# A change to a kernel

A Trainium2 kernel in raw Bass. Each change is traced through the code before it is run; then its result is given, and at the end why.

## The inputs

From the reference program:

~~~python
kernel_name = 'mk_vit_tower_cls_d1_tok_img512_r4_8c1fb7'
~~~

The reference program's inputs, by name, type and shape:

~~~text
x: float32 [32, 1, 128, 128]
cls_tok: float32 [1, 1, 128]
L0_tok_W1_w: float32 [128, 256]
L0_tok_W1_b: float32 [128]
L0_tok_W1_sw: float32 [128, 256]
L0_tok_W1_sb: float32 [128]
L0_tok_W2_w: float32 [128, 256]
L0_tok_W2_b: float32 [128]
L0_tok_W2_sw: float32 [128, 256]
L0_tok_W2_sb: float32 [128]
L0_tok_W3_w: float32 [128, 128]
L0_tok_W3_b: float32 [128]
L0_tok_eps_in1: float32 [256]
L0_tok_eps_out1: float32 [128]
L0_tok_eps_in2: float32 [256]
L0_tok_eps_out2: float32 [128]
L0_attn_Wq: float32 [128, 128]
L0_attn_bq: float32 [128]
L0_attn_Wk: float32 [128, 128]
L0_attn_bk: float32 [128]
L0_attn_Wv: float32 [128, 128]
L0_attn_bv: float32 [128]
L0_attn_Wo: float32 [128, 128]
L0_attn_bo: float32 [128]
L0_attn_rel_k: float32 [137, 16]
L0_attn_rel_v: float32 [137, 16]
L0_ffn_Wr: float32 [8, 128]
L0_ffn_br: float32 [8]
L0_ffn_W1: float32 [8, 128, 256]
L0_ffn_b1: float32 [8, 256]
L0_ffn_W2: float32 [8, 256, 128]
L0_ffn_b2: float32 [8, 128]
~~~

## The kernel

This version passes the check below. Parts that the changes do not touch are left out, as marked.

~~~python
from contextlib import ExitStack
import numpy as np
import concourse.bass as bass
from concourse import mybir
ALU = mybir.AluOpType
ACT = mybir.ActivationFunctionType
AX_X = mybir.AxisListType.X
F32 = mybir.dt.float32
F32R = mybir.dt.float32r
P = 128
IMG = 32
NPATCH = 64
PAIRS = IMG // 2
TOK = IMG * NPATCH
C = 128
PIX = 256
H, HD = 8, 16
PJ = H // 2
HALF = P // 2
QC = NPATCH + 1
# ... lines 21 to 29 left out
NT = PAIRS + 1
FB = ALL // 5
GROUPS = [range(4 * g, min(4 * g + 4, NT)) for g in range(5)]
LAST = [range(16, 17), range(0, 4), range(4, 8), range(8, 12), range(12, 14), range(14, 16)]
AHEAD = 4
K_ID, K_PE, K_E8, K_VM, K_E8T = 0, 128, 256, 384, 512
K_PM, K_HP, K_KP, K_PR, K_PRIO = 640, 644, 646, 648, 664
K_ALL = 672
V_B1, V_SB1, V_EO1, V_B2, V_SB2, V_EO2, V_BQ, V_BK, V_BV, V_FB1 = 0, 1, 2, 3, 4, 5, 6, 7, 8, 9
NVEC = V_FB1 + E * FH // P
M_W3, M_WR, M_RK, M_RV, M_XC = 0, 128, 136, 265, 330
# ... lines 41 to 46 stand in the diff
def constants():
    p = np.arange(P)[:, None]
    c = np.arange(P)[None, :]
    k = np.zeros((P, K_ALL), np.float32)
    k[:, K_ID:K_ID + P] = p == c
    pos = np.arange(NPATCH, dtype=np.float32)[:, None]
    div = np.exp(np.arange(0, C, 2, dtype=np.float32) * np.float32(-np.log(10000.0) / C))
    ang = pos * div
    pe = np.stack([np.sin(ang), np.cos(ang)], axis=-1).reshape(NPATCH, C)
    k[:, K_PE:K_PE + C] = np.concatenate([pe, pe], axis=0)
    k[:, K_E8:K_E8 + P] = p // HD == c % H
    k[:, K_VM:K_VM + P] = p % 2 == (c // HD) % 2
    k[:, K_E8T:K_E8T + P] = p % H == c // HD
    k[:, K_PM:K_PM + 2] = (p // 32) % 2 == np.arange(2)
    k[:, K_HP:K_HP + 2] = (p // HD) % 2 == np.arange(2)
    k[:, K_KP:K_KP + 2] = p // NPATCH == np.arange(2)
    k[:, K_PR:K_PR + PAIRS] = p // H == np.arange(PAIRS)
    k[:, K_PRIO:K_PRIO + E] = E - np.arange(E)[None, :]
    return k
def vit_kernel(nc, consts, x, cls_tok, W1_w, W1_b, W1_sw, W1_sb, W2_w, W2_b, W2_sw, W2_sb, W3_w, W3_b,
               eps_in1, eps_out1, eps_in2, eps_out2, Wq, bq, Wk, bk, Wv, bv, Wo, bo, rel_k, rel_v,
               Wr, br, fW1, fb1, fW2, fb2, out):
    with ExitStack() as ctx:
        def sb(name, cols, parts=P):
            return ctx.enter_context(nc.sbuf_tensor(name, [parts, cols], F32))
# ... lines 72 to 74 left out
        bank = [banks[:, 512 * i:512 * (i + 1)] for i in range(8)]
        kc = sb("kc", K_ALL)
        ident = kc[:, K_ID:K_ID + P]
        region_c = sb("region_c", PJ * IMG * QC)
        PT = region_c[:, :].rearrange("p (j b q) -> p j b q", j=PJ, b=IMG)
# ... lines 80 to 83 left out
        HB = region_d[:, :].rearrange("p (u s t) -> p u s t", u=2, s=2)
        pc_rep = region_d[:, 2 * TOK + 64:2 * TOK + 576].rearrange("p (u h d) -> p u h d", u=4, h=H)
        wprep = region_d[:, 0:1024].rearrange("p (w i) -> p w i", w=4)
        ei = region_d[:, 1024:1536]
        ei_root = region_d[:, 1536:2048]
        ei_sign = region_d[:, 2048:2560]
        wn = region_d[:, 2560:3072].rearrange("p (w i) -> p w i", w=2)
        rvd = region_d[:, 3072:3072 + QC * HD].rearrange("p (q d) -> p q d", q=QC)
        QT = sb("QT", ALL)
        xn2T = QT
        KT = sb("KT", NT * P)
# ... lines 95 to 105 stand in the diff
        OTc = OT[:, TOK:ALL]
        vbd = sb("vbd", IMG * C)
        VBD = vbd[:, :].rearrange("p (b c) -> p b c", b=IMG)
        RVBD = sb("RVBD", QC * 32)
        RV = RVBD[:, :].rearrange("p (q s d) -> p q s d", q=QC, s=2)
        stb = sb("stb", 1024)
        ST = [stb[:, 0:512], stb[:, 512:1024]]
        tmpx = sb("tmpx", 8 * QC)
        misc = sb("misc", M_ALL)
        W3T = misc[:, M_W3:M_W3 + C]
# ... lines 116 to 130 left out
        rel_rows = sb("rel_rows", 3 * C)
# ... lines 132 to 139 left out
        nb = sb("nb", 4)
        stats = sb("stats", NT * 6)
        mv = sb("mv", NT * 2)
        ve = sb("ve", NT)
        rstd = sb("rstd", NT)
        nmr = sb("nmr", NT)
        mhalf = sb("mhalf", 4)
        clsv = sb("clsv", 8)
        kcq = sb("kcq", NPATCH)
        vcq = sb("vcq", NPATCH)
# ... lines 150 to 156 stand in the diff
        ntop = sb("ntop", 4 * H)
# ... lines 158 to 164 stand in the diff
        combT = vbd[:, 0:5 * P]
        combP = vbd[:, 5 * P:10 * P]
        comb = combP.rearrange("p (t e) -> p t e", e=32)
        early = ExitStack()
        region_a = early.enter_context(nc.sbuf_tensor("region_a", [P, 8192], F32))
        xraw = region_a[:, 0:4096].rearrange("p (s n) -> p s n", s=2)
        xperm = region_a[:, 4096:8192]
        A2 = region_a[:, :].rearrange("p (j b q) -> p j b q", j=PJ, b=IMG)
        region_b = early.enter_context(nc.sbuf_tensor("region_b", [P, 4096], F32))
        xT = region_b[:, :].rearrange("p (r t) -> p r t", r=2)
        KM = region_b[:, :].rearrange("p (t s) -> p t s", s=2)
        early.close()
        w1_sb = sb("w1_sb", E * FH)
        w2_all = sb("w2_all", E * 2 * C)
        w2_sb = w2_all[:, :].rearrange("p (e s d) -> p e s d", e=E, s=2)
        w1_hi, w1_lo, x_hi, x_lo = (ctx.enter_context(nc.sbuf_tensor(n, [P, w], F32R)) for n, w in (
            ("w1_hi", E * FH), ("w1_lo", E * FH), ("x_hi", ALL), ("x_lo", ALL)))
        names = """d_const d_rows d_bias d_w1 d_w2 d_x0 d_x1 d_x2 d_small d_rel d_rvd d_attn d_ffn d_fw1 d_out d_out2 w1hi_ok w1_split
        xlo_ok xloD_ok xhi_ok vec_ps vecs_ok eo_act ei_act wn_ok wnT_ps wnT_okA wnT_ok cls_n misc_ps misc_ok nb_ok d_w0
# ... lines 184 to 190 stand in the diff
        S = {n: sem(n) for n in names}
        def chain(eng, name):
            n = [0]
            def link(ins):
                n[0] += 1
                ins.then_inc(S[name], 1)
                eng.wait_ge(S[name], n[0])
            return link
        UNITS = [(e, blk, s) for blk in range(5) for e in range(2) for s in range(2)]
        UNITS += [(e, blk, s) for e in range(2, E) for blk in range(5) for s in range(2)]
# ... lines 201 to 211 left out
            return AHEAD + 2 + c
        def out_done(u):
            return u + 1 if u < AHEAD else u - 1
        def out_bank(u):
            return 4 + u % 4
        def a2_bank(i, g):
            return (2, 4, 0, 2, 0, 2, 0, 2)[i] + g
        def group(p):
            return p // 2 if p < PAIRS - 2 else p - 7
        def closes(p):
# ... lines 222 to 229 stand in the diff
        @block.sync
        def _(sp_):
            xv = x.rearrange("(s b) o (i r) w -> s (b o i) (r w)", s=2, i=8)
            for half in range(2):
                sp_.dma_start(xraw[:, 0, half * 1024:(half + 1) * 1024],
                              xv[0, :, half * 1024:(half + 1) * 1024]).then_inc(S[f"d_x{half}"], 16)
            for r, b in ((V_EO1, eps_out1), (V_EO2, eps_out2), (V_B1, W1_b), (V_SB1, W1_sb), (V_B2, W2_b),
                         (V_SB2, W2_sb)):
                sp_.dma_start(rows[r:r + 1, :], b.unsqueeze(0)).then_inc(S["d_rows"], 16)
            for i, w in enumerate((W2_w, W2_sw)):
# ... lines 240 to 243 left out
            for par in range(2):
                src = bass.AP(tensor=rel_v.tensor, offset=rel_v.offset + 5 * HD, ap=[[HD, NPATCH], [1, QC * HD]])
                sp_.dma_start(region_d[NPATCH * par:NPATCH * par + NPATCH, 3072:3072 + QC * HD], src).then_inc(S["d_rvd"], 16)
# ... lines 247 to 249 left out
            sp_.wait_ge(S["st_ok"], 5)
# ... lines 251 to 253 left out
            sp_.wait_ge(S["st_ok"], 10)
            for f in range(4):
                sp_.dma_start(h0v[32 * f:32 * f + 32, :, :], oq[f]).then_inc(S["d_h0q"], 16)
            sp_.wait_ge(S["st_ok"], PAIRS)
# ... lines 258 to 260 left out
            for g, tiles in enumerate(LAST[1:], 1):
                sp_.wait_ge(S["acc_ok"], out_done(out_expert(E - 1, g)))
                tt = slice(tiles[0], tiles[-1] + 1)
# ... lines 264 to 267 left out
        def _(pool):
# ... lines 269 to 271 left out
            for r, b in ((V_BQ, bq), (V_BK, bk), (V_BV, bv)):
                g.dma_start(rows[r:r + 1, :], b.unsqueeze(0)).then_inc(S["d_bias"], 16)
            g.dma_start(clsr[0:IMG, :], cls_tok.rearrange("a b c -> (a b) c").to_broadcast([IMG, C]))\
                .then_inc(S["d_cls"], 16)
            g.dma_start(w3[:, :], W3_w).then_inc(S["d_w3"], 16)
            g.dma_start(rel_rows[:, 0:C].rearrange("p (h d) -> p h d", h=H),
                        relk8[4:132].to_broadcast([P, H, HD])).then_inc(S["d_rel"], 16)
            g.dma_start(rel_rows[0:1, C:2 * C].rearrange("p (h d) -> p h d", h=H),
                        relk8[132:133].to_broadcast([1, H, HD])).then_inc(S["d_rel"], 16)
            g.dma_start(rel_rows[0:65, 2 * C:3 * C].rearrange("p (h d) -> p h d", h=H),
                        relv8[4:69].to_broadcast([65, H, HD])).then_inc(S["d_rel"], 16)
            g.dma_start(wr[0:E, :], Wr).then_inc(S["d_rel"], 16)
            g.dma_start(posb[:, :], W3_b.unsqueeze(0).to_broadcast([P, C])).then_inc(S["d_small"], 16)
            g.dma_start(bob[:, :], bo.unsqueeze(0).to_broadcast([P, C])).then_inc(S["d_small"], 16)
            g.dma_start(brb[:, :], br.unsqueeze(0).to_broadcast([P, E])).then_inc(S["d_small"], 16)
# ... lines 287 to 291 left out
            g.tensor_tensor(clsn[0:1, 2:3], clsn[0:1, 1:2], mhalf[0:1, 0:1], ALU.pow).then_inc(S["rstd_c"], 1)
            bb = [P, BLK // NPATCH, NPATCH]
# ... lines 294 to 297 left out
            def class_key(n):
                b = slice(n * BLK, (n + 1) * BLK)
# ... lines 300 to 306 left out
                g.tensor_tensor(tc_[:, b].rearrange("p (b q) -> p b q", q=NPATCH),
                                QT[:, b].rearrange("p (b q) -> p b q", q=NPATCH),
                                kcq[:, :].unsqueeze(1).to_broadcast(bb), ALU.mult).then_inc(S["tc_ok"], 1)
# ... lines 310 to 314 left out
            for n in range(NBLK):
                hv = h0[:, n * BLK:(n + 1) * BLK].rearrange("p (t c) -> p t c", c=C)
                ins = g.tensor_tensor(hv, hv, bob[:, :].unsqueeze(1).to_broadcast([P, TPB, C]), ALU.add)
# ... lines 318 to 320 left out
            def difference(p):
                n, slots, cols = members(p)
                pool.wait_ge(S["top_ok"], p + 1)
                if p >= 4:
                    pool.wait_ge(S["pc_ok"], group(p - 4) + 1)
                g.tensor_tensor(SPc[:, slots], ntop[:, cols].rearrange("p (n h) -> p n h", h=H),
                                nSc[:, (p - n + 1) * H:(p + 1) * H].rearrange("p (n h) -> p n h", h=H), ALU.subtract)\
                    .then_inc(S["dc_ok"], 1)
            def class_share(p):
                n, slots, cols = members(p)
                pool.wait_ge(S["r_ok"], group(p) + 1)
# ... lines 332 to 338 stand in the diff
                g.tensor_tensor(ev, ev, rv, ALU.mult).then_inc(S["pn_ok"], 1)
            def repeat(u):
                pool.wait_ge(S["pc_ok"], group(2 * u + 1) + 1)
                if u >= 2:
                    pool.wait_ge(S["pcT_ps"], u - 1)
                g.tensor_copy(pc_rep[:, 2 * (u % 2):2 * (u % 2) + 2, :, :].rearrange("p r h d -> p (r h) d"),
                              PcA[:, 16 * u:16 * u + 16].unsqueeze(2).to_broadcast([P, 16, HD]))\
# ... lines 346 to 372 stand in the diff
                m, w = (P, TPB) if n < NBLK else (IMG, 1)
                t = slice(n * TPB, n * TPB + w)
                pool.wait_ge(S["ve2_ok"], n + 1)
                g.tensor_tensor(rstd[0:m, t], ve[0:m, t], mhalf[0:m, 0:w], ALU.pow).then_inc(S["rstd2_ok"], 1)
                if n < 3:
                    pool.wait_ge(S["rstd2_ok"], n + 1)
                    pool.wait_ge(S["nm_ok"], n + 1)
                    g.tensor_tensor(nmr[0:m, t], nmr[0:m, t], rstd[0:m, t], ALU.mult).then_inc(S["nmr_ok"], 1)
            deviation2(0)
            deviation2(1)
# ... lines 383 to 386 left out
        def _(act):
            a = nc.scalar
            link = chain(act, "act_c")
            a.dma_start(kc[:, :], consts).then_inc(S["d_const"], 16)
            for i, v in enumerate((eps_in1, eps_in2)):
                a.dma_start(ei[:, i * PIX:(i + 1) * PIX], v.unsqueeze(0).to_broadcast([P, PIX]))\
                    .then_inc(S["d_w1"], 16)
            def evac_xT(t):
                act.wait_ge(S["xT_ps"], t + 1)
                s, r, jh = t // 4, (t // 2) % 2, t % 2
                dst = xT[:, r, s * 1024:(s + 1) * 1024].rearrange("p (m g j) -> p g m j", g=2, j=4)[:, jh]
                a.activation(dst, bank[t % 2][:, :].rearrange("p (j m) -> p m j", j=4), ACT.Copy)\
                    .then_inc(S["xT_evA"], 1)
            def mish(n):
                b = slice(n * BLK, (n + 1) * BLK)
# ... lines 402 to 405 left out
            def root_sign(i):
                b = slice(i * PIX, (i + 1) * PIX)
# ... lines 408 to 433 left out
            def evac_xn(n):
                b = slice(n * BLK, (n + 1) * BLK)
                act.wait_ge(S["xnT_ps"], n + 1)
                a.activation(xnT[:, b], bank[2 + n % 2][:, :], ACT.Copy).then_inc(S["xnT_ok"], 1)
            def evac_qk(n):
                b = slice(n * BLK, (n + 1) * BLK)
# ... lines 440 to 445 left out
            def evac_v(n):
# ... lines 447 to 449 left out
                for b2 in range(2):
                    for s in range(2):
                        last = a.activation(
                            VBD[NPATCH * s:NPATCH * (s + 1), 8 * n + b2:8 * n + 8:2, :]
                            .rearrange("p r (j s d) -> p r j s d", s=2, d=HD)[:, :, :, s],
                            bank[n % 2][NPATCH * b2:NPATCH * (b2 + 1), :]
# ... lines 456 to 465 left out
            for i in range(8):
                act.wait_ge(S["a2_ps"], i + 1)
                a.activation(A2[:, 0:2, :, 8 * i:8 * i + 8].rearrange("p j b q -> p (j b) q"),
                             bank[a2_bank(i, 0)].rearrange("p (q m) -> p m q", q=8), ACT.Copy)\
                    .then_inc(S["a2_evA"], 1)
                if i == 1:
                    act.wait_ge(S["q0z_ok"], 1)
                    a.activation(q0w[:, 24:32], kc[:, K_E8:K_E8 + H], ACT.Copy, scale=clsv[:, 0:1])\
                        .then_inc(S["q0_ok"], 1)
                    a.activation(q0r, kc[:, K_E8:K_E8 + 32], ACT.Copy, scale=clsv[:, 0:1]).then_inc(S["q0_ok"], 1)
            for i in range(1, PAIRS + 1):
                if i == 4:
                    act.wait_ge(S["cx_ok"], 1)
# ... lines 479 to 490 stand in the diff
                last.then_inc(S["e_ok"], 1)
                if closes(p):
                    n, slots, cols = members(p)
                    act.wait_ge(S["dc_ok"], group(p) + 1)
                    a.activation(SPc[:, slots], SPc[:, slots], ACT.Exp).then_inc(S["ec_ok"], 1)
            a.preload_act_table_set("gelu_and_others")
            act.wait_ge(S["d_fw1"], 16)
            a.activation(w1_hi[:, :], w1_sb[:, :], ACT.Copy).then_inc(S["w1hi_ok"], 1)
            def evac_x2(n):
                m = BLK if n < NBLK else IMG
# ... lines 501 to 552 left out
            for g, tiles in enumerate(LAST[1:], 1):
                act.wait_ge(S["acc_ok"], out_done(out_expert(E - 1, g)))
                tt = slice(tiles[0], tiles[-1] + 1)
# ... lines 556 to 559 left out
        def _(dve):
            v = nc.vector
            link = chain(dve, "dve_c")
            def mark(ins):
                marks[0] += 1
                ins.then_inc(S["dve_m"], 1)
                return marks[0]
            def after(n):
                dve.wait_ge(S["dve_m"], n)
# ... lines 569 to 575 left out
            def evac_xT(t):
                dve.wait_ge(S["xT_ps"], t + 1)
                s, r, jh = t // 4, (t // 2) % 2, t % 2
                dst = xT[:, r, s * 1024:(s + 1) * 1024].rearrange("p (m g j) -> p g m j", g=2, j=4)[:, jh]
                v.tensor_copy(dst, bank[t % 2][:, :].rearrange("p (j m) -> p m j", j=4)).then_inc(S["xT_evD"], 1)
# ... lines 581 to 586 left out
            v.tensor_tensor(ei[:, 0:PIX], ei_root[:, 0:PIX], ei_sign[:, 0:PIX], ALU.mult)
            dve.wait_ge(S["eo_act"], 2)
            link(v.tensor_tensor(eo[:, 6:8], eo[:, 2:4], eo[:, 4:6], ALU.mult))
            for w in range(2):
                dve.wait_ge(S["d_w2" if w else "d_w0"], 32)
                if w == 1:
                    evac_xT(3)
                    dve.wait_ge(S["ei_act"], 4)
                    link(v.tensor_tensor(ei[:, PIX:2 * PIX], ei_root[:, PIX:2 * PIX], ei_sign[:, PIX:2 * PIX],
                                         ALU.mult))
                link(v.scalar_tensor_tensor(wn[:, w, :], wprep[:, 2 * w + 1, :], eo[:, 6 + w:7 + w],
                                            ei[:, w * PIX:(w + 1) * PIX], op0=ALU.mult, op1=ALU.mult))
                v.tensor_tensor(wn[:, w, :], wn[:, w, :], wprep[:, 2 * w, :], ALU.add).then_inc(S["wn_ok"], 1)
            link(v.tensor_tensor(nb[:, 2:4], vecs[:, V_SB1:V_SB2 + 1:3], eo[:, 6:8], ALU.mult))
# ... lines 601 to 610 left out
            dve.wait_ge(S["rstd_c"], 1)
            link(v.tensor_copy(sml[0:1, 0:1], clsn[0:1, 2:3]))
            v.tensor_scalar(clsn[0:1, :], clsr[0:1, :], mv[0:1, 0:1], sml[0:1, 0:1], ALU.subtract, ALU.mult)\
# ... lines 614 to 616 left out
            for s in range(2):
                v.tensor_scalar(RV[:, :, s, :], rvd, kc[:, K_KP + s:K_KP + s + 1], None, ALU.mult)
            dve.wait_ge(S["d_small"], 112)
            link(v.tensor_tensor(posb[:, :], posb[:, :], kc[:, K_PE:K_PE + C], ALU.add))
            def inner(n):
                b = slice(n * BLK, (n + 1) * BLK)
                dve.wait_ge(S["in_ps"], n + 1)
                dve.wait_ge(S["gate_ok"], n + 1)
                v.scalar_tensor_tensor(xi[:, b], bank[IN_BANKS[n]][:, :], nb[:, 1:2], gate[:, b], op0=ALU.add,
                                       op1=ALU.mult).then_inc(S["xi_ok"], 1)
            def embed(n):
                b = slice(n * BLK, (n + 1) * BLK)
                dve.wait_ge(S["y_ps"], n + 1)
                v.tensor_tensor(h0[:, b].rearrange("p (t c) -> p t c", c=C),
                                bank[Y_BANKS[n]][:, :].rearrange("p (t c) -> p t c", c=C),
                                posb[:, :].unsqueeze(1).to_broadcast([P, TPB, C]), ALU.add)\
# ... lines 633 to 635 left out
            def moments(src, n, w, m, done):
# ... lines 637 to 643 left out
                if done == "ve2_ok" and n < 3:
                    v.tensor_scalar(nmr[0:m, n * TPB:n * TPB + w], both[:, :, 0], -1.0, None, ALU.mult)\
# ... lines 646 to 648 left out
            def normalise(src, n, w, m, wait, done, read, count):
# ... lines 650 to 652 left out
                for i in range(w):
                    t = n * TPB + i
                    last = v.tensor_scalar(ST[n % 2][0:m, i * C:(i + 1) * C], src[0:m, t * C:(t + 1) * C],
                                           mv[0:m, 2 * t:2 * t + 1], rstd[0:m, t:t + 1], ALU.subtract, ALU.mult)
                last.then_inc(S[done], 1)
            def masked_queries(n):
                b = slice(n * BLK, (n + 1) * BLK)
                dve.wait_ge(S["QT_ok"], n + 1)
                for j in range(2):
                    last = v.tensor_scalar(QPf[:, j, b], QT[:, b], kc[:, K_PM + j:K_PM + j + 1], None, ALU.mult)
                last.then_inc(S["QP_ok"], 1)
            def masked_keys(n):
                b = slice(n * BLK, (n + 1) * BLK)
                dve.wait_ge(S["KT_ok"], n + 1)
                for s in range(2):
                    last = v.tensor_scalar(KM[:, b, s], KT[:, b], kc[:, K_HP + s:K_HP + s + 1], None, ALU.mult)
# ... lines 669 to 673 left out
            for s in range(2):
                v.tensor_scalar(RKB[:, :, s], relkT, kc[:, K_HP + s:K_HP + s + 1], None, ALU.mult)\
# ... lines 676 to 680 left out
            link(v.tensor_tensor(clsv[:, 4:5], clsv[:, 3:4], clsv[:, 0:1], ALU.mult))
# ... lines 682 to 715 left out
            def add(p):
                dve.wait_ge(S["s1_ps"], p + 1)
# ... lines 718 to 720 left out
                if p >= 2:
                    dve.wait_ge(S["s_ps"], p - 1)
                v.tensor_tensor(ST[p % 2].rearrange("p (g j m) -> p g j m", g=2, j=2),
                                banks[:, 0:1024].rearrange("p (g h j m) -> p g h j m", g=2, h=2, j=2)[:, :, 0],
                                A2[:, :, 2 * p:2 * p + 2, :].rearrange("p (g j) b q -> p g j (b q)", g=2), ALU.add)\
                    .then_inc(S["st_ok"], 1)
            def softmax(p, r, new, u):
                if r is not None and closes(r):
                    n, slots, cols = members(r)
                    dve.wait_ge(S["ec_ok"], group(r) + 1)
                    if r >= 4:
                        dve.wait_ge(S["pn_ok"], r - 3)
# ... lines 733 to 740 stand in the diff
                    dve.wait_ge(S["s_ps"], p + 1)
                    most = mark(v.tensor_reduce(top[:, o].rearrange("p (j s) -> p j s", j=PJ),
                                                bank[2 + p % 2][:, :].rearrange("p (j k s) -> p j s k", j=PJ, s=2),
                                                axis=AX_X, op=ALU.max))
                    after(most)
                    if p >= 4:
                        dve.wait_ge(S["e_ok"], p - 3)
# ... lines 748 to 753 stand in the diff
                    class_key(u)
                if new is not None:
                    add(new)
            def probs(p):
                dve.wait_ge(S["pt_ps"], p + 1)
                v.tensor_copy(PT[:, :, 2 * p:2 * p + 2, 0:NPATCH],
                              bank[4 + p % 2][:, :].rearrange("p (j b q) -> p j b q", j=PJ, b=2)).then_inc(S["pt_ok"], 1)
            m2, c00, r2 = sml[:, 2:4], sml[:, 4:5], sml[:, 6:8]
            def class_scores():
                dve.wait_ge(S["c0_ps"], 1)
# ... lines 764 to 767 left out
                v.tensor_tensor(cv[:, :, 0:NPATCH], cps, m2.unsqueeze(2).to_broadcast([P, 2, NPATCH]), ALU.subtract)
                v.tensor_scalar(cv[:, :, NPATCH], m2, -1.0, c00, ALU.mult, ALU.add).then_inc(S["cx_ok"], 1)
            def class_probs():
                dve.wait_ge(S["cexp_ok"], 1)
                link(v.tensor_reduce(r2, cv, axis=AX_X, op=ALU.add))
                v.reciprocal(sml[:, 8:10], r2).then_inc(S["cr_ok"], 1)
            def class_turned():
                dve.wait_ge(S["p0T_ps"], 1)
                for s in range(2):
                    hs = slice(NPATCH * s, NPATCH * (s + 1))
                    last = v.tensor_copy(PT[hs, :, :, NPATCH].rearrange("p j (r b) -> p j r b", b=2),
                                         bank[6][hs, 0:256].rearrange("p (b r j s) -> p j r b s", b=2, r=PAIRS, j=PJ)
                                         [:, :, :, :, s])
                last.then_inc(S["ptc_ok"], 1)
            v.memset(tmpx[:, :].rearrange("p (n q) -> p n q", q=QC)[:, :, NPATCH], 0.0)
# ... lines 783 to 785 left out
            link(v.tensor_scalar(nSc[:, :], Sc[:, :], -SCALE, None, ALU.mult))
            def outputs(u):
                dve.wait_ge(S["w1_ps"], u + 1)
                o = bank[6 + u % 2][:, 0:4 * QC].rearrange("p (b q) -> p b q", b=4)
                dve.wait_ge(S["pcx_ok"], u + 1)
                v.scalar_tensor_tensor(OT[:, :].rearrange("p (q b) -> p q b", b=IMG)[:, :, 4 * u:4 * u + 4]
                                       .rearrange("p q b -> p b q"), o,
                                       vecs[:, V_BV:V_BV + 1], own(u), op0=ALU.add, op1=ALU.add).then_inc(S["w1_ev"], 1)
            def own(u):
                return tmpx[:, 4 * QC * (u % 2):4 * QC * (u % 2) + 4 * QC].rearrange("p (b q) -> p b q", q=QC)
            def class_key(u):
                if u == 0:
                    dve.wait_ge(S["cb_ok"], 1)
                dve.wait_ge(S["pcT_ps"], u + 1)
                if u >= 2:
                    dve.wait_ge(S["w1_ev"], u - 1)
# ... lines 802 to 827 stand in the diff
                o = OT[:, n * BLK:(n + 1) * BLK]
                v.tensor_tensor(o, bank[REL_BANKS[n]][:, :], o, ALU.add).then_inc(S["o_ok"], 1)
            def attended_class():
                dve.wait_ge(S["w2_ps"], 5)
                link(v.tensor_tensor(OTc, bank[4][:, 0:IMG], OTc, ALU.add))
                v.scalar_tensor_tensor(OTc, bank[4][:, IMG:2 * IMG], clsv[:, 5:6], OTc, op0=ALU.mult,
                                       op1=ALU.add).then_inc(S["oc_ok"], 1)
            def residual(n):
                if n < NBLK:
                    dve.wait_ge(S["d_h0q"], 64)
                    dve.wait_ge(S["op_ps"], n + 1)
                    b = slice(n * BLK, (n + 1) * BLK)
# ... lines 840 to 846 left out
            def low(n):
                b = slice(n * BLK, n * BLK + (BLK if n < NBLK else IMG))
# ... lines 849 to 881 left out
            prio = kc[:, K_PRIO:K_PRIO + E].unsqueeze(1).to_broadcast(full)
            def over(r):
                return r.unsqueeze(2).to_broadcast(full)
# ... lines 885 to 888 left out
            v.tensor_tensor(lv[:, 0:PAIRS, :], lp[:, 0:PAIRS, :],
                            brb[:, :].unsqueeze(1).to_broadcast([P, PAIRS, E]), ALU.add)
# ... lines 891 to 895 left out
            link(v.reciprocal(rs_[:, NT:2 * NT], m1))
            link(v.tensor_tensor(ra, lv, over(rs_[:, NT:2 * NT]), ALU.mult))
            link(v.tensor_reduce(m1, ra, axis=AX_X, op=ALU.max))
            link(v.tensor_tensor(rb, ra, over(m1), ALU.is_equal))
            link(v.tensor_tensor(rb, rb, prio, ALU.mult))
            link(v.tensor_reduce(m1, rb, axis=AX_X, op=ALU.max))
            link(v.tensor_tensor(rb, rb, over(m1), ALU.is_equal))
            link(v.scalar_tensor_tensor(rc, rb, -2.0, ra, op0=ALU.mult, op1=ALU.add))
            link(v.tensor_reduce(m1, rc, axis=AX_X, op=ALU.max))
            link(v.tensor_tensor(rc, rc, over(m1), ALU.is_equal))
            link(v.tensor_tensor(rc, rc, prio, ALU.mult))
# ... lines 907 to 909 left out
            v.tensor_tensor(cb, ra, rd, ALU.mult).then_inc(S["comb_ok"], 1)
# ... lines 911 to 920 left out
            for e in range(E):
                for g, tiles in enumerate(groups(e)):
# ... lines 923 to 933 left out
                    for i, t in enumerate(tiles):
                        m = P if t < PAIRS else IMG
                        last = v.scalar_tensor_tensor(acc[0:m, t, :], bank[out_bank(u)][0:m, i * C:(i + 1) * C],
                                                      comb[0:m, t, e:e + 1], acc[0:m, t, :],
                                                      op0=ALU.mult, op1=ALU.add)
                    last.then_inc(S["acc_ok"], 1)
        @block.tensor
        def _(pe):
            t_ = nc.tensor
            def mm(o, l, r, start=True, stop=True):
                return t_.matmul(o, l, r, start=start, stop=stop)
            def patches(t):
# ... lines 946 to 949 left out
                for j in range(4):
                    src = (2 * s + r) * 1024 + (4 * jh + j) * P
                    last = t_.transpose(bank[t % 2][:, j * P:(j + 1) * P], xperm[:, src:src + P], ident)
                last.then_inc(S["xT_ps"], 1)
            def embed1(w, n):
                b = slice(n * BLK, (n + 1) * BLK)
# ... lines 956 to 964 left out
            def keep_warm(times, spare=7):
                for _ in range(times):
                    mm(bank[spare][:, 0:P], ident, ident)
# ... lines 968 to 973 left out
            t_.transpose(bank[2][:, 0:NVEC], rows[0:NVEC, :], ident[0:NVEC, 0:NVEC]).then_inc(S["vec_ps"], 1)
# ... lines 975 to 977 left out
            def turn_weights(w):
                pe.wait_ge(S["wn_ok"], w + 1)
                for r in range(2):
                    last = t_.transpose(bank[3][:, (2 * w + r) * P:(2 * w + r + 1) * P],
                                        wn[:, w, r * P:(r + 1) * P], ident)
# ... lines 983 to 997 left out
            t_.transpose(o[:, M_W3:M_W3 + C], w3[:, :], ident)
            t_.transpose(o[:, M_WR:M_WR + E], wr[0:E, :], ident[0:E, 0:E])
            t_.transpose(o[:, M_RK:M_RK + P], rel_rows[:, 0:C], ident)
            t_.transpose(o[:, M_RK + P:M_RK + P + 1], rel_rows[0:1, C:2 * C], ident[0:1, 0:1])
            t_.transpose(o[:, M_RV:M_RV + 65], rel_rows[0:65, 2 * C:3 * C], ident[0:65, 0:65])
            t_.transpose(o[:, M_XC:M_XC + 1], clsn[0:1, :], ident[0:1, 0:1]).then_inc(S["misc_ps"], 1)
# ... lines 1004 to 1017 left out
            def turn1(n):
# ... lines 1019 to 1025 left out
                for i in range(TPB):
                    last = t_.transpose(bank[2 + n % 2][:, i * P:(i + 1) * P], ST[n % 2][:, i * C:(i + 1) * C], ident)
                last.then_inc(S["xnT_ps"], 1)
            def queries_keys(n):
                b = slice(n * BLK, (n + 1) * BLK)
# ... lines 1031 to 1071 left out
            def turn_cls(n):
                pe.wait_ge(S["tc_ok"], n + 1)
                for i in range(TPB):
                    t = n * TPB + i
                    last = t_.transpose(bank[4 + n][:, i * P:(i + 1) * P], tc_[:, t * P:(t + 1) * P], ident)
# ... lines 1077 to 1082 left out
            for i in range(8):
# ... lines 1084 to 1088 left out
                for q8 in range(8):
                    q = 8 * i + q8
                    for g in range(2):
                        r = slice(HALF * g, HALF * (g + 1))
# ... lines 1093 to 1100 left out
            def scores(p):
# ... lines 1102 to 1105 left out
                else:
                    pe.wait_ge(S["st_ok"], p)
                if p >= 6 and p % 2 == 0:
                    turn_pc((p - 6) // 2)
                for b2 in range(2):
                    im = 2 * p + b2
                    for g in range(2):
                        r = slice(HALF * g, HALF * (g + 1))
                        o = bank[g][:, 0:256].rearrange("p (j b q) -> p j b q", j=2, b=2)
                        last = mm(o[:, :, b2, :],
                                  KM[r, im * NPATCH:(im + 1) * NPATCH, :].rearrange("p t s -> p (t s)"), QP[r, :, im, :])
                last.then_inc(S["s1_ps"], 1)
            def turn_scores(p):
                pe.wait_ge(S["st_ok"], p + 1)
                if p >= 2:
                    pe.wait_ge(S["top_ok"], p - 1)
                    pe.wait_ge(S["e_ok"], p - 1)
                for j in range(PJ):
                    last = t_.transpose(bank[2 + p % 2][:, j * P:(j + 1) * P], ST[p % 2][:, j * P:(j + 1) * P], ident)
                last.then_inc(S["s_ps"], 1)
            def class_products(i):
# ... lines 1127 to 1129 left out
                for g in range(4):
                    r = 4 * g + i
                    mm(bank[7][32 * g:32 * g + 32, 0:P], q0w[:, 24 - H * i:56 - H * i], KT[:, r * P:(r + 1) * P],
                       i == 0, False)
            def turn_probs(p):
                pe.wait_ge(S["pn_ok"], p + 1)
                if p == PAIRS - 1:
                    pe.wait_ge(S["half_ok"], 1)
                if p >= 2:
                    pe.wait_ge(S["pt_ok"], p - 1)
# ... lines 1140 to 1146 stand in the diff
                pe.wait_ge(S["pt_ok"], p + 1)
                if p == 0:
                    pe.wait_ge(S["ptc_ok"], 1)
                if u >= 2:
                    pe.wait_ge(S["w1_ev"], u - 1)
                for b2 in range(2):
                    im = 2 * p + b2
                    c0 = (im % 4) * QC
                    for j in range(PJ):
                        last = mm(bank[6 + u % 2][32 * j:32 * j + 32, c0:c0 + QC], VBD[:, im, 32 * j:32 * j + 32],
                                  PT[:, j, im, :])
                if p % 2 == 1:
                    last.then_inc(S["w1_ps"], 1)
            def turn_pc(u):
                pe.wait_ge(S["rep_ok"], u + 1)
                if u >= 2:
                    pe.wait_ge(S["pcx_ok"], u - 1)
                for i in range(2):
                    last = t_.transpose(bank[u % 2][:, 256 + i * P:256 + (i + 1) * P],
                                        pc_rep[:, 2 * (u % 2) + i, :, :].rearrange("p h d -> p (h d)"), ident)
# ... lines 1167 to 1173 stand in the diff
                    scores(p + 1)
                if p < 2:
                    class_products(2 * p)
                    class_products(2 * p + 1)
                if p == 1:
                    for g in range(4):
                        mm(bank[7][32 * g:32 * g + 32, 0:P], q0r,
                           relkT[:, 65:129].unsqueeze(1).to_broadcast([P, 2, NPATCH]), False, True)
                    mm(bank[7][:, P:P + 1], kc[:, K_E8:K_E8 + P], clsv[:, 4:5]).then_inc(S["c0_ps"], 1)
                if PAIRS <= p < PAIRS + 2:
                    if p == PAIRS:
                        pe.wait_ge(S["pcx_ok"], 5)
# ... lines 1186 to 1200 stand in the diff
                    pe.wait_ge(S["w1_ev"], 8)
                if n == 3:
                    pe.wait_ge(S["pcx_ok"], 8)
                for i in part:
                    q = 16 * n + i
                    for j in range(PJ):
                        last = mm(bank[REL_BANKS[n]][32 * j:32 * j + 32, i * IMG:(i + 1) * IMG],
                                  RVBD[:, 32 * (63 - q):32 * (63 - q) + 32], PT[:, j, :, q])
# ... lines 1209 to 1214 stand in the diff
                              PT[:, j, :, NPATCH])
                last.then_inc(S["w2_ps"], 1)
            def project(n):
                pe.wait_ge(S["o_ok"], n + 1)
                if n == 0:
                    pe.wait_ge(S["pcx_ok"], 8)
                for i in range(TPB):
                    t = n * TPB + i
                    last = mm(bank[OP_BANKS[n]][:, i * C:(i + 1) * C], OT[:, t * P:(t + 1) * P], wo)
                last.then_inc(S["op_ps"], 1)
            def turn2(n):
# ... lines 1226 to 1228 left out
                for i in range(TPB if n < 4 else 1):
                    m = P if n < 4 else IMG
                    last = t_.transpose(bank[7][:, i * P:i * P + m], ST[n % 2][0:m, i * C:(i + 1) * C], ident[0:m, 0:m])
                last.then_inc(S["x2T_ps"], 1)
            def up(e, blk):
                for s in range(2):
# ... lines 1235 to 1237 left out
                    w = slice(e * FH + s * P, e * FH + (s + 1) * P)
                    t = slice(blk * FB, (blk + 1) * FB)
# ... lines 1240 to 1312 left out
            def base(c, g, m=P):
                r = slice(32 * c, 32 * c + E)
# ... lines 1315 to 1327 left out
            for g in range(4):
                t_.transpose(bank[out_bank(AHEAD)][:, g * P:(g + 1) * P], combP[:, g * P:(g + 1) * P], ident)
            t_.transpose(bank[out_bank(AHEAD + 1)][0:IMG, 0:IMG], combP[0:IMG, 4 * P:4 * P + IMG], ident[0:IMG, 0:IMG])\
# ... lines 1331 to 1371 left out
~~~

## The check

Each version is built for the chip and then run in the instruction-level simulator with its race detector on. The run must end, and the outputs must be finite and agree with the reference within bounds. A version can fail by a data race, a semaphore race, a deadlock, NaN or inf, wrong values, a read of memory that it has not written, or a refusal by the build. The simulator fills memory that was never written with NaN and refuses most reads of bytes that still belong to an earlier tile.

## Change 1, to the kernel above

~~~diff
--- before.py
+++ after.py
@@ -41,6 +41,7 @@
 M_ALL = 331
 IN_BANKS = (6, 7, 0, 1)
 Y_BANKS = (3, 5, 4, 5)
+RING = 5
 OP_BANKS = (1, 2, 3, 5)
 REL_BANKS = (4, 5, 6, 0)
 CLS = 128 + M_ALL
@@ -95,11 +96,12 @@
         acc = KT[:, :].rearrange("p (t c) -> p t c", t=NT)
         h0 = sb("h0", TOK)
         h0v = h0[:, :].rearrange("p (t c) -> p t c", c=C)
-        region_e = sb("region_e", 4 * 520)
+        region_e = sb("region_e", RING * 512)
         xi = region_e
         tc_ = region_e
-        SP = [region_e[:, 520 * i:520 * i + 520] for i in range(4)]
-        SPc = region_e[:, :].rearrange("p (n c) -> p n c", n=4)[:, :, 512:520]
+        SP = [region_e[:, 512 * i:512 * i + 512] for i in range(RING)]
+        spc = sb("spc", 4 * H)
+        SPc = spc[:, :].rearrange("p (n h) -> p n h", h=H)
         xnT = sb("xnT", ALL)
         OT = xnT
         OTq = OT[:, :].rearrange("p (q b) -> p q b", b=IMG)
@@ -150,7 +152,7 @@
         Sc = sb("Sc", PAIRS * H)
         cx = sb("cx", 2 * QC)
         cv = cx[:, :].rearrange("p (b k) -> p b k", b=2)
-        p0d = sb("p0d", 4 * NPATCH)
+        p0d = rel_rows[:, 0:4 * NPATCH]
         sml = sb("sml", 16)
         p0x = sb("p0x", IMG)
         top = sb("top", 2 * H)
@@ -158,7 +160,7 @@
         esum = sb("esum", 4 * H)
         rsum = sb("rsum", 4 * H)
         nSc = sb("nSc", PAIRS * H)
-        PcA = sb("PcA", PAIRS * H)
+        PcA = rel_rows[:, 4 * NPATCH:4 * NPATCH + PAIRS * H]
         lg = sb("lg", NT * E)
         rt = sb("rt", 4 * NT * E)
         rs_ = sb("rs_", 2 * NT)
@@ -184,7 +186,7 @@
         d_cls d_w3 xperm_ok xT_ps xT_evA xT_evD g_ps gate_ok  in_ps xi_ok y_ps h0_ok ve_ok
         rstd_ok xn_ok xnT_ps xnT_ok vz_ok q_ps k_ps v_ps QT_ok KT_ok QP_ok KM_ok VBD_ok cls_ps clsv_ok a2_ps
         a2_evA a2_evD kcq_ok tc_ok q0z_ok q0_ok tcT_ps tc_red c0_ps cx_ok cexp_ok p0d_ok p0T_ps ptc_ok pc_m ve_c
-        rstd_c s1_ps st_ok s_ps top_ok dc_ok e_ok ec_ok cr_ok r_ok half_ok pn_ok pc_ok pt_ps pt_ok w1_ps w1_ev rep_ok pcT_ps pcx_ok
+        rstd_c s1_ps st_ok s_ps top_ok dc_ok e_ok ec_ok cr_ok p0x_ok r_ok half_ok pn_ok pc_ok pt_ps pt_ok w1_ps w1_ev rep_ok pcT_ps pcx_ok
         w2_ps o_ok oc_ok op_ps opc_ps h1_ok h1a_ok h1c_ok ve2_ok rstd2_ok xn2_ok x2T_ps x2T_ok  lg_ps
         lg_ok lexp_ok comb_ok cT_ps cT_ok base_ps acc_ok h_ps gelu_ok y2_ps cz_ok lz_ok cb_ok xn2D_ok h0o_ok d_h0s d_h0q nm_ok nmr_ok relkb_ok dve_c dve_m act_c
         pool_c""".split()
@@ -222,8 +224,8 @@
             return p % 2 == 1 or p >= PAIRS - 2
         def members(p):
             n = 2 if p < PAIRS - 2 else 1
-            first = (p - n + 1) % 4
-            return n, slice(first, first + n), slice(H * first, H * (first + n))
+            c = (p - n + 1) % 4
+            return n, slice(c, c + n), slice(H * c, H * (c + n))
         block = ctx.enter_context(nc.Block())
         relk8 = rel_k.unsqueeze(1)
         relv8 = rel_v.unsqueeze(1)
@@ -332,7 +334,7 @@
                 g.tensor_tensor(PcA[:, (p - n + 1) * H:(p + 1) * H].rearrange("p (n h) -> p n h", h=H), SPc[:, slots],
                                 rsum[:, cols].rearrange("p (n h) -> p n h", h=H), ALU.mult).then_inc(S["pc_ok"], 1)
             def normalised(p):
-                e_, r_ = SP[p % 4], rsum[:, H * (p % 4):H * (p % 4) + H]
+                e_, r_ = SP[p % RING], rsum[:, H * (p % 4):H * (p % 4) + H]
                 js = PJ if p < PAIRS - 1 else PJ // 2
                 ev = e_[:, 0:P * js].rearrange("p (j s k) -> p j s k", j=js, s=2)
                 rv = r_[:, 0:2 * js].rearrange("p (j s) -> p j s", j=js).unsqueeze(3).to_broadcast([P, js, 2, NPATCH])
@@ -346,27 +348,33 @@
                     .then_inc(S["rep_ok"], 1)
             def class_probs():
                 pool.wait_ge(S["cr_ok"], 1)
-                link(g.tensor_tensor(sml[:, 10:12], cv[:, :, NPATCH], sml[:, 8:10], ALU.mult))
-                g.tensor_tensor(p0x[:, :].rearrange("p (r b) -> p r b", b=2),
-                                kc[:, K_PR:K_PR + PAIRS].unsqueeze(2).to_broadcast([P, PAIRS, 2]),
-                                sml[:, 10:12].unsqueeze(1).to_broadcast([P, PAIRS, 2]), ALU.mult)
                 g.tensor_tensor(p0d[:, :].rearrange("p (b s k) -> p b s k", b=2, s=2),
                                 cv[:, :, 0:NPATCH].unsqueeze(2).to_broadcast([P, 2, 2, NPATCH]),
                                 sml[:, 8:10].unsqueeze(2).unsqueeze(3).to_broadcast([P, 2, 2, NPATCH]), ALU.mult)\
                     .then_inc(S["p0d_ok"], 1)
+            def class_share_all():
+                link(g.tensor_tensor(sml[:, 10:12], cv[:, :, NPATCH], sml[:, 8:10], ALU.mult))
+                g.tensor_tensor(p0x[:, :].rearrange("p (r b) -> p r b", b=2),
+                                kc[:, K_PR:K_PR + PAIRS].unsqueeze(2).to_broadcast([P, PAIRS, 2]),
+                                sml[:, 10:12].unsqueeze(1).to_broadcast([P, PAIRS, 2]), ALU.mult)\
+                    .then_inc(S["p0x_ok"], 1)
             for p in range(PAIRS + 2):
                 r = p - 2
-                if r >= 0 and closes(r):
+                if 0 <= r < PAIRS - 2 and closes(r):
                     class_share(r)
-                    normalised(r - 1 if r < PAIRS - 2 else r)
+                    normalised(r - 1)
                 if p < PAIRS and closes(p):
                     difference(p)
-                if 0 <= r < PAIRS - 2 and closes(r):
-                    normalised(r)
-                if p >= 3 and p % 2 == 1:
-                    repeat((p - 3) // 2)
-                if p == 3:
+                if p >= 4 and p % 2 == 0:
+                    if p < PAIRS:
+                        pool.wait_ge(S["top_ok"], p + 1)
+                    normalised(p - 3)
+                    repeat((p - 4) // 2)
+                if p == 4:
                     class_probs()
+                if p == 7:
+                    class_share_all()
+            repeat(PAIRS // 2 - 1)
             pool.wait_ge(S["w1hi_ok"], 1)
             g.tensor_tensor(w1_lo[:, :], w1_sb[:, :], w1_hi[:, :].bitcast(F32), ALU.subtract).then_inc(S["w1_split"], 1)
             def deviation2(n):
@@ -479,12 +487,13 @@
                     a.activation(cx[:, :], cx[:, :], ACT.Exp, scale=SCALE).then_inc(S["cexp_ok"], 1)
                 p = i - 1
                 act.wait_ge(S["top_ok"], p + 1)
+                if p >= RING:
+                    act.wait_ge(S["pt_ps"], p - RING + 1)
                 if p >= 4:
-                    act.wait_ge(S["pt_ps"], p - 3)
                     act.wait_ge(S["r_ok"], group(p - 4) + 1)
                 o = H * (p % 4)
                 src = bank[2 + p % 2][:, :].rearrange("p (j k s) -> p j s k", j=PJ, s=2)
-                dst = SP[p % 4][:, 0:512].rearrange("p (j s k) -> p j s k", j=PJ, s=2)
+                dst = SP[p % RING][:, 0:512].rearrange("p (j s k) -> p j s k", j=PJ, s=2)
                 for h in range(H):
                     last = a.activation(dst[:, h // 2, h % 2], src[:, h // 2, h % 2], ACT.Exp, scale=SCALE,
                                         bias=ntop[:, o + h:o + h + 1], accum_out=esum[:, o + h:o + h + 1])
@@ -733,8 +742,7 @@
                         dve.wait_ge(S["pc_ok"], group(r - 4) + 1)
                     total = v.tensor_tensor(esum[:, cols].rearrange("p (n h) -> p n h", h=H),
                                             esum[:, cols].rearrange("p (n h) -> p n h", h=H), SPc[:, slots], ALU.add)
-                    after(mark(total))
-                    v.reciprocal(rsum[:, cols], esum[:, cols]).then_inc(S["r_ok"], 1)
+                    total = mark(total)
                 if p is not None:
                     o = slice(H * (p % 2), H * (p % 2) + H)
                     o4 = slice(H * (p % 4), H * (p % 4) + H)
@@ -748,6 +756,9 @@
                         dve.wait_ge(S["dc_ok"], group(p - 4) + 1)
                     v.scalar_tensor_tensor(ntop[:, o4], top[:, o], -SCALE, nSc[:, p * H:(p + 1) * H], op0=ALU.mult,
                                            op1=ALU.min).then_inc(S["top_ok"], 1)
+                if r is not None and closes(r):
+                    after(total)
+                    v.reciprocal(rsum[:, cols], esum[:, cols]).then_inc(S["r_ok"], 1)
                 if u is not None:
                     if new is not None:
                         dve.wait_ge(S["s1_ps"], new + 1)
@@ -802,26 +813,28 @@
                 v.tensor_tensor(own(u)[:, :, 0:NPATCH], bank[u % 2][:, 256:512].rearrange("p (b q) -> p b q", q=NPATCH),
                                 vcq[:, :].unsqueeze(1).to_broadcast([P, 4, NPATCH]), ALU.mult)\
                     .then_inc(S["pcx_ok"], 1)
-            for p in range(PAIRS + 6):
+            for p in range(PAIRS + 7):
+                if PAIRS <= p < PAIRS + 4:
+                    probs(p - 4)
                 softmax(p if p < PAIRS else None, p - 2 if 0 <= p - 2 < PAIRS else None,
                         p + 1 if p + 1 < PAIRS else None, (p - 5) // 2 if 5 <= p < 20 and p % 2 == 1 else None)
                 if p == PAIRS + 1:
                     dve.wait_ge(S["r_ok"], group(PAIRS - 1) + 1)
                     js = PJ // 2
-                    ev = SP[(PAIRS - 1) % 4][:, P * js:512].rearrange("p (j s k) -> p j s k", j=js, s=2)
+                    ev = SP[(PAIRS - 1) % RING][:, P * js:512].rearrange("p (j s k) -> p j s k", j=js, s=2)
                     rv = rsum[:, H * ((PAIRS - 1) % 4) + 2 * js:H * ((PAIRS - 1) % 4) + H]\
                         .rearrange("p (j s) -> p j s", j=js).unsqueeze(3).to_broadcast([P, js, 2, NPATCH])
                     v.tensor_tensor(ev, ev, rv, ALU.mult).then_inc(S["half_ok"], 1)
-                if 3 <= p < PAIRS + 3:
-                    probs(p - 3)
+                if p == 6:
+                    class_turned()
+                if 4 <= p < PAIRS:
+                    probs(p - 4)
                 if p == 2:
                     class_scores()
                 if p == 3:
                     class_probs()
-                if p == 5:
-                    class_turned()
-                if p >= 6 and p % 2 == 1:
-                    outputs((p - 7) // 2)
+                if p >= 8 and p % 2 == 0:
+                    outputs((p - 8) // 2)
             dve.wait_ge(S["w1_ev"], 8)
             def attended(n):
                 dve.wait_ge(S["w2_ps"], n + 1)
@@ -1140,7 +1153,7 @@
                 elif p == 0:
                     pe.wait_ge(S["tc_red"], 2)
                 for j in range(PJ):
-                    last = t_.transpose(bank[4 + p % 2][:, j * P:(j + 1) * P], SP[p % 4][:, j * P:(j + 1) * P], ident)
+                    last = t_.transpose(bank[4 + p % 2][:, j * P:(j + 1) * P], SP[p % RING][:, j * P:(j + 1) * P], ident)
                 last.then_inc(S["pt_ps"], 1)
             def values(p):
                 u = p // 2
@@ -1167,7 +1180,7 @@
                 last.then_inc(S["pcT_ps"], 1)
             scores(0)
             turn_cls(3)
-            for p in range(PAIRS + 5):
+            for p in range(PAIRS + 6):
                 if p < PAIRS:
                     turn_scores(p)
                 if p + 1 < PAIRS:
@@ -1186,15 +1199,15 @@
                     keep_warm(5 if p == PAIRS else 3, spare=0)
                 if p >= PAIRS - 1 and p % 2 == 1:
                     turn_pc((p - 5) // 2)
-                if 0 <= p - 3 < PAIRS:
-                    turn_probs(p - 3)
-                if p == 4:
+                if 0 <= p - 4 < PAIRS:
+                    turn_probs(p - 4)
+                if p == 5:
                     pe.wait_ge(S["p0d_ok"], 1)
                     for b2 in range(2):
                         last = t_.transpose(bank[6][:, b2 * P:(b2 + 1) * P], p0d[:, b2 * P:(b2 + 1) * P], ident)
                     last.then_inc(S["p0T_ps"], 1)
-                if p >= 5:
-                    values(p - 5)
+                if p >= 6:
+                    values(p - 6)
             pe.wait_ge(S["pt_ok"], PAIRS)
             def relative(n, part):
                 if n == 2:
@@ -1209,6 +1222,7 @@
                 if 15 in part:
                     last.then_inc(S["w2_ps"], 1)
             def relative_class():
+                pe.wait_ge(S["p0x_ok"], 1)
                 mm(bank[4][:, IMG:2 * IMG], kc[:, K_E8T:K_E8T + P], p0x[:, :])
                 for j in range(PJ):
                     last = mm(bank[4][32 * j:32 * j + 32, 0:IMG], RVBD[:, 32 * NPATCH:32 * NPATCH + 32],
~~~

### Trace

**Step 1. The hunks in order.**
- `RING = 5` is added.
- `region_e` goes from 2080 to 2560 columns and `SP` becomes five slots of 512. `SPc` moves to a new `spc` of 32 columns.
- `p0d` moves onto `rel_rows[:, 0:256]`, and `PcA` onto `rel_rows[:, 256:384]`.
- Semaphore `p0x_ok` is added. `members` only renames a local.
- `normalised` indexes SP by `% RING`, with `rsum` still by 4.
- The Pool loop is rewritten: a narrower condition on `class_share`, normalising on even p, `repeat` moved, `class_share_all` split out, and a trailing `repeat(7)`.
- ACT waits `pt_ps` with the lag of RING.
- DVE: the reciprocal moves after `top_ok`, `probs` lags by 4, and `class_turned` and `outputs` come later.
- PE: `turn_probs` lags by 4, `values` by 6, and `relative_class` waits `p0x_ok`.

**Step 2. Storage.** The column change is +480 +32 -256 -128 = +128 columns, or 512 bytes per partition. The total cannot be formed from the printed lines and the growth is small. `tc_` needs 2048 columns and 2560 remain. `rel_rows` has 3*128 = 384 columns, so 256 + 128 fits exactly.

**Step 3. Are the old contents of `rel_rows` still needed when Pool writes `p0d` or `PcA`?** Its printed readers are the PE transposes that end in `misc_ps`, long before `scores(0)`. Pool's first `PcA` write follows `pool.wait_ge(S["r_ok"], ...)`. That count comes from DVE after `s_ps`, which PE raises later than `misc_ps`. The PSUM and TensorE pages of the Trainium skill state that matmuls complete in program order, so this write is ordered. `p0d` is written after `cr_ok` and after a wait on `top_ok` >= 5, which closes the same way.

**Step 4. ACT's reuse of SP.** Tiles 0 to 4 use slots 0 to 4 with no `pt_ps` wait. Tile 5 waits `pt_ps` >= 1, so tile 0 in slot 0 has been transposed. Tile 15 waits >= 11, which covers tile 10, the former owner of slot 0. `esum` keeps four slots and still has `r_ok >= group(p - 4) + 1`. Slot 4 lies at columns 2048 to 2560, outside `tc_`. The other slots lie inside it, as a region that PE has turned with `turn_cls(3)` before `turn_scores(0)`. No fault is found here.

**Step 5. Reciprocal on DVE.** In `softmax(7, 5, ...)` `total` is marked, `most` is marked afterwards, and `after(total)` stands before the reciprocal. For r=5 the `rsum` slots 0 and 1 are overwritten, and `pn_ok` >= 2 says tiles 0 and 1 were multiplied. For r=15 the slot is 3, last used by tile 11, and the wait is `pn_ok` >= 12. When `p` is None the mark of `total` is still made. This is ordered.

**Step 6. Pool loop by hand, early trips.**
- p=1: `difference(1)`.
- p=3: r=1, `class_share(1)`, `normalised(0)`, `difference(3)`.
- p=4: waits `top_ok` >= 5, then `normalised(1)`, `repeat(0)`, `class_probs()`.
- p=5: `class_share(3)`, `normalised(2)`, `difference(5)`.
- p=6: waits `top_ok` >= 7, then `normalised(3)`, `repeat(1)`.
- p=7: `class_share(5)`, `normalised(4)`, `difference(7)`, `class_share_all()`.

Could the new `top_ok` waits form a cycle in these trips? PE's p=5 trip runs `scores(6)` with `turn_pc(0)`, which needs `rep_ok` >= 1. Pool gives that at p=4 once DVE has done `softmax(4)`. DVE's p=5 `class_key(0)` then gets `pcT_ps`. PE's p=7 trip needs `rep_ok` >= 2, given at Pool p=6 after DVE's p=6 top. DVE's `class_turned()` at p=6 needs `p0T_ps`, raised in PE's p=5 trip after `turn_probs(1)`, which needs `pn_ok` >= 2 from Pool p=4. The early pipeline moves.

**Step 7. Pool loop, last trips.** `closes(p)` is true for odd p and for p >= 14.
- p=13: r=11, `class_share(11)`, `normalised(10)`, `difference(13)`.
- p=14: r=12 does not close; `difference(14)`; then waits `top_ok` >= 15, `normalised(11)`, `repeat(5)`.
- p=15: r=13, `class_share(13)`, `normalised(12)`, `difference(15)`.
- p=16: r=14. The condition `if 0 <= r < PAIRS - 2 and closes(r):` asks 14 < 14, which is false. The even branch does `normalised(13)` and `repeat(6)`.
- p=17: r=15, and 15 < 14 is false. p is odd, so nothing is issued.

After the loop comes `repeat(PAIRS // 2 - 1)`, that is `repeat(7)`.

Who then does tiles 14 and 15? In the old code `if r >= 0 and closes(r)` called `class_share(14)` and `normalised(14)` at p=16, and the same for 15 at p=17. No printed line replaces these calls.

**Step 8. Counts that result.** `class_share` raises `pc_ok` once per call. The calls are for r = 1, 3, 5, 7, 9, 11, 13, so the count is 7. `repeat(7)` waits `pc_ok` >= `group(2 * u + 1) + 1`, with `group(15)` = 15 - 7 = 8, so >= 9. The value stops at 7. `repeat(6)` needs `group(13) + 1` = 7 and passes, so Pool halts exactly at `repeat(7)`.

`normalised` ran for tiles 0 to 13, which leaves `pn_ok` at 14. PE's `turn_probs(14)` waits `pn_ok` >= 15 at its p=18 trip. It never passes, and DVE's `probs(14)` waits `pt_ps` >= 15 behind it.

**Step 9. Could another engine raise the two counts?** DVE's `half_ok` block covers only the second half of tile 15 and raises `half_ok` alone. The printed DVE code otherwise only waits on `pc_ok` and `pn_ok`, and the printed ACT code names neither. The new Pool loop stands complete in the diff. The left-out lines are unchanged from a version in which Pool's calls supplied all 9 and 16. If they raised these semaphores as well, the exact waits would have been loose before.

**Step 10. Remaining places.** `outputs(0)` at DVE p=8 follows PE's `values(1)` at p=7, which needs `pt_ok` >= 2 from DVE p=5. `class_key(2)` at p=9 waits `w1_ev` >= 1, given at p=8. PE's `relative_class` waits `p0x_ok`, which Pool raises at p=7. These close, and no earlier race shows.

**Step 11. Weighing.** The missing `class_share` and `normalised` calls for tiles 14 and 15 stop both Pool and PE on every schedule. No race or stale read was found ahead of them. The forecast is a run that never ends, with Pool waiting for `pc_ok` 9 and PE for `pn_ok` 15.

Verdict before the run: it deadlocks (chance of passing: 3 in 100).

### Result

The version deadlocked.

~~~text
DeadlockException: Deadlock detected!
simulate(): machine quiescent with 18 timeline(s) still parked — deadlock:
  core 0 I-1288: parked on SemWait { wait: SyncWait { sync_type: semaphore, id: 193, ant_name: Some("pt_ps"), wait_mode: sem_ge_imm, wait_value: Some(15), wait_reg: None }, receive_overhead_ns: 7 }
  core 0 I-234: parked on SemWait { wait: SyncWait { sync_type: semaphore, id: 192, ant_name: Some("pc_ok"), wait_mode: sem_ge_imm, wait_value: Some(9), wait_reg: None }, receive_overhead_ns: 8 }
  core 0 I-2499: parked on SemWait { wait: SyncWait { sync_type: semaphore, id: 191, ant_name: Some("pn_ok"), wait_mode: sem_ge_imm, wait_value: Some(15), wait_reg: None }, receive_overhead_ns: 12 }
  core 0 I-558: parked on SemWait { wait: SyncWait { sync_type: semaphore, id: 232, ant_name: Some("nmr_ok"), wait_mode: sem_ge_imm, wait_value: Some(1), wait_reg: None }, receive_overhead_ns: 8 }
[cut]
~~~

## Trying a fix

Steps 7 and 8 found this: `class_share` and `normalised` are never called for tiles 14 and 15, so Pool parks on `pc_ok` 9 and PE on `pn_ok` 15. DVE's `pt_ps` 15 follows. Both calls must return, after `normalised(13)`, because `pn_ok` counts tiles in order.

~~~diff
--- before.py
+++ after.py
@@ -375,4 +375,7 @@
                 if p == 7:
                     class_share_all()
+                if r >= PAIRS - 2:
+                    class_share(r)
+                    normalised(r)
             repeat(PAIRS // 2 - 1)
             pool.wait_ge(S["w1hi_ok"], 1)
~~~

Trips 16 and 17 now bring `pc_ok` to 9 and `pn_ok` to 16, with tile 13 normalised and `repeat(6)` issued before Pool waits for tile 14. DVE's `probs(13)` and its later reciprocal for tile 15 can therefore proceed, and `repeat(7)` passes. No storage is added. The risk is a fault beyond the old halt, in the tail or in left-out code, which the deadlock kept hidden; the recounted tail waits make it small. Chance of passing: 88 in 100.

The patched version deadlocked.

~~~text
DeadlockException: Deadlock detected!
simulate(): machine quiescent with 18 timeline(s) still parked — deadlock:
  core 0 I-1307: parked on SemWait { wait: SyncWait { sync_type: semaphore, id: 195, ant_name: Some("w1_ps"), wait_mode: sem_ge_imm, wait_value: Some(8), wait_reg: None }, receive_overhead_ns: 11 }
  core 0 I-245: parked on SemWait { wait: SyncWait { sync_type: semaphore, id: 208, ant_name: Some("ve2_ok"), wait_mode: sem_ge_imm, wait_value: Some(1), wait_reg: None }, receive_overhead_ns: 35 }
  core 0 I-247: parked on DeviceAcquire { device: Engine { engine: Pool, component: WAIT_STAGE }, role: OTHER, parts: DeviceParts { mask: 65535, mode: 0 } }
  core 0 I-2552: parked on SemWait { wait: SyncWait { sync_type: semaphore, id: 197, ant_name: Some("rep_ok"), wait_mode: sem_ge_imm, wait_value: Some(9), wait_reg: None }, receive_overhead_ns: 12 }
[cut]
~~~

### A second try, on top of the first

The first fault is gone: the waits for `pc_ok` 9 and `pn_ok` 15 have passed, and a second fault that they hid now shows. PE is parked on `rep_ok` 9, a count only `turn_pc(8)` asks for. The change's `range(PAIRS + 6)` adds trip p=21, and `if p >= PAIRS - 1 and p % 2 == 1:` has no upper bound, so it calls `turn_pc((21 - 5) // 2)`. Pool's repeats are u=0 to 7, eight in all. PE never reaches `values(15)` of that trip, so DVE's `outputs(7)` waits for `w1_ps` 8, and Pool's `ve2_ok` 1 most likely waits behind DVE. The list is cut. The trip is needed for `values(15)`; the guard must end after p=19, as DVE's `p < 20` for `class_key` does. The other printed tail calls are bounded or match their range.

~~~diff
--- before.py
+++ after.py
@@ -1201,5 +1201,5 @@
                         pe.wait_ge(S["pcx_ok"], 5)
                     keep_warm(5 if p == PAIRS else 3, spare=0)
-                if p >= PAIRS - 1 and p % 2 == 1:
+                if PAIRS - 1 <= p < PAIRS + 4 and p % 2 == 1:
                     turn_pc((p - 5) // 2)
                 if 0 <= p - 4 < PAIRS:
~~~

PE now calls `turn_pc` for u=5, 6 and 7 at p=15, 17 and 19, which matches eight repeats and eight `class_key` calls. At p=21 it goes straight to `values(15)`, which brings `w1_ps` to 8 and frees `outputs(7)`. No needed work is dropped and no buffer moves. What remains is a fault in code after the loops, partly left out, which no run of this change has reached yet on PE or DVE; the printed bank and count waits there close. Chance of passing: 90 in 100.

The patched version passed the check.

The passing run confirms both hunks together, though the patched version was not run on a chip. The patch cures both faults: it issues the four lost Pool calls and bars only a `turn_pc` call that has no repeat. It gives up no part of the change, and it adds no wait beyond those inside the restored calls, such as the `r_ok` wait in `class_share`. The first try's sentence "the recounted tail waits make it small" was wrong, as trip 21 on PE had been missed. The second try's remark on `ve2_ok` is an inference, since the lines that raise `ve2_ok` are left out; the passing run agrees with it.

## Why change 1 failed

The rule comes from the code: a `wait_ge` passes only if the increments issued add up to at least the value it names, and a call with no matching producer parks its engine. Before the change, `if r >= 0 and closes(r):` served the last two tiles, and `range(PAIRS + 5)` ended before a ninth turn. A chip would hang too: the Trainium skill's page on debugging hangs lists unsatisfiable semaphore waits as a cause.

The trace in hindsight. The forecast was right. Steps 7 and 8 decided it, and their counts recompute: `pc_ok` 7 against 9, `pn_ok` 14 against 15. The first message shows only the awaited values; the reached counts come from the code. Step 10 is incomplete: "These close" holds for the waits it names, but the trip that `range(PAIRS + 6)` adds on PE was not run by hand, and step 1 does not list the widened loop ranges. Step 9 rests partly on left-out lines by inference; the first message agrees with it. The passing run of the patched version raises no objection in the simulator to the `rel_rows` and `SP` reuse of steps 3 and 4.

To carry over. When a software pipeline's lags and loop bounds change, count each semaphore's total increments against its highest wait, and run the tail trips by hand on every engine, including any trip that a widened range adds.
